# A change to a kernel

A Trainium2 kernel in raw Bass. Each change is traced through the code before it is run; then its result is given, and at the end why.

## The inputs

From the reference program:

~~~python
kernel_name = 'mk_cond_resid_d4_seqx_r8_704b70'
~~~

The reference program's inputs, by name, type and shape:

~~~text
x: float32 [8, 128, 512]
itok_B_0_7: int32 [8]
itok_B_0_2: int32 [8]
itok_Bx16_0_63: int32 [8, 16]
itok_B_207_1644: int32 [8]
itok_B_0_23: int32 [8]
L0_cond_W: float32 [512, 512]
L0_cond_Wr: float32 [8, 512]
L0_cond_A: float32 [8, 16, 512]
L0_cond_B: float32 [8, 512, 16]
L1_cond_W: float32 [512, 512]
L1_cond_lora_A: float32 [5, 512, 32]
L1_cond_lora_B_w: float32 [512, 32]
L2_cond_Wq: float32 [4096, 512]
L2_cond_Wk: float32 [1024, 512]
L2_cond_Wv: float32 [1024, 512]
L2_cond_Wo: float32 [512, 4096]
L2_cond_q_norm_w: float32 [128]
L2_cond_k_norm_w: float32 [128]
L2_cond_k_cache: float32 [64, 32, 8, 128]
L2_cond_v_cache: float32 [64, 32, 8, 128]
L3_cond_W: float32 [512, 512]
L3_cond_b: float32 [512]
L3_cond_lora_As: float32 [32, 512, 16]
L3_cond_lora_Bs: float32 [32, 16, 512]
~~~

## The kernel

This version passes the check below. Parts that the changes do not touch are left out, as marked.

~~~python
from contextlib import ExitStack
import numpy as np
import concourse.bass as bass
from concourse import mybir
FP32 = mybir.dt.float32
FP32R = mybir.dt.float32r
BF16 = mybir.dt.bfloat16
I32 = mybir.dt.int32
U32 = mybir.dt.uint32
ALU = mybir.AluOpType
ACT = mybir.ActivationFunctionType
B, T, DM = 8, 128, 512
P = 128
KC = DM // P
E, R0 = 8, 16
R1, R3 = 32, 16
HQ, HK, D = 32, 8, 128
REP = HQ // HK
PAGES, PSIZE, NPP = 64, 32, 16
L = NPP * PSIZE
NK = L + T
KT = NK // P
KCT = L // P
N_IT = HK * B
EPS = 1e-6
LANG_BIAS, SCALING0, SCALING1, SCALING3 = 5.0, 2.0, 0.5, 2.0
MASKED = -1e30
# ... lines 28 to 36 stand in the diff
C3 = float(np.float32(TWO_PI - C1 - C2))
ROUND = float(1.5 * 2**23)
PI_BELOW = float(np.float32(3.1415925))
def ge(eng, sem, value):
    if isinstance(value, int) and value <= 0:
        return
    eng.wait_ge(sem, value)
def wait_apart(eng, sem, value, passed):
    eng.wait_ge(sem, value)
    if not isinstance(value, int):
        eng.sem_inc(passed, 1)
def matmul3(pe, out, lhs, rhs, start, stop):
    pe.matmul(out, lhs[0], rhs[0], start=start, stop=False)
    pe.matmul(out, lhs[0], rhs[1], start=False, stop=False)
    return pe.matmul(out, lhs[1], rhs[0], start=False, stop=stop)
def f32(ap):
    return ap.bitcast(FP32)
def build(nc, x, xT, W, a1, b1, a3, b3, bcat0, bias3, kv_cache, table, q_w, k_w, inv_freq, ids, out):
    ctx = ExitStack()
    with ctx:
        def sb(name, shape, dt=FP32):
            return ctx.enter_context(nc.sbuf_tensor(name, shape, dt))
        def sem(name):
            return ctx.enter_context(nc.semaphore(name))
        resid = sb("resid", [P, B, DM])
        xTr = sb("xTr", [P, B, KC, T])
        WH = sb("WH", [P, 2 * WG], FP32R)
        WL = sb("WL", [P, 2 * WG], FP32R)
        Wraw = sb("Wraw", [P, WPIECE])
        ident = sb("ident", [P, P])
        tabs = sb("tabs", [P, B, 4, D])
        mask_all = sb("mask_all", [P, B, L], BF16)
        mask = sb("mask", [P, NK], BF16)
        adapters = sb("adapters", [P, B * KC * R1])
        adapter_rows = sb("adapter_rows", [P, 2 * B + 1], U32)
        select = sb("select", [P, 2, B])
        chosen = sb("chosen", [P, 2])
        key_rows = sb("key_rows", [P, N_IT * KCT], U32)
        rows = sb("rows", [P, KCT], U32)
        biasb = sb("biasb", [P, DM])
        neg_half = sb("neg_half", [P, 8])
        XH = sb("XH", [P, KC, T], FP32R)
        XL = sb("XL", [P, KC, T], FP32R)
        KV = sb("KV", [P, KT, 2 * D])
        VH = sb("VH", [P, KT, D], FP32R)
        VL = sb("VL", [P, KT, D], FP32R)
        KTH = sb("KTH", [P, NK], FP32R)
        KTL = sb("KTL", [P, NK], FP32R)
        QTH = sb("QTH", [P, REP * T], FP32R)
        QTL = sb("QTL", [P, REP * T], FP32R)
        rt1 = sb("rt1", [P, (REP + 1) * D])
        rt2 = sb("rt2", [P, (REP + 1) * D])
        roped = sb("roped", [P, (REP + 1) * D])
        knew = sb("knew", [P, D])
        S = sb("S", [P, REP, NK])
        PH = sb("PH", [P, 3, REP * T], FP32R)
        PL = sb("PL", [P, 3, REP * T], FP32R)
        OH = sb("OH", [P, REP * T], FP32R)
        OL = sb("OL", [P, REP * T], FP32R)
# ... lines 96 to 103 left out
        SP = [ctx.enter_context(nc.psum_tensor(f"SP{i}", [P, 1024], FP32)) for i in range(2)]
        PP = [ctx.enter_context(nc.psum_tensor(f"PP{i}", [P, 512], FP32)) for i in range(2)]
        MA = ctx.enter_context(nc.psum_tensor("MA", [P, 512], FP32))
        MB = ctx.enter_context(nc.psum_tensor("MB", [P, 512], FP32))
        def wcol(piece):
            return ((piece + NPIECE) % (2 * NPIECE)) * WPIECE
        passed = sem("passed")
        def piece_col(i):
            return ((i + 2 * NPIECE) % (2 * NPIECE)) * WPIECE
        def split(eng, hi, lo, src, hi_done, count):
            eng.tensor_scalar(hi, src, 1.0, 1.0, ALU.mult, ALU.mult).then_inc(hi_done, 1)
            wait_apart(eng, hi_done, count, passed)
            return eng.tensor_tensor(lo, src, f32(hi), ALU.subtract)
# ... lines 117 to 393 stand in the diff
        nc.gpsimd.indirect_dma_start(v["adapters"][:, b * n:(b + 1) * n], None, a_rows, bass.IndirectOffsetOnAxis(
            ap=v["adapter_rows"][:, layer * B + b:layer * B + b + 1], axis=0)).then_inc(loaded, 16)
    if layer:
        nc.gpsimd.indirect_dma_start(v["adapters"][:, B * n:B * n + DM], None, v["b3"], bass.IndirectOffsetOnAxis(
            ap=v["adapter_rows"][:, 2 * B:2 * B + 1], axis=0)).then_inc(loaded, 16)
def over_batches(eng, body):
    half = B // 2
    body(0, 0, 0)
    body(1, 1, half)
    with eng.Fori(1, half - 1) as m:
        body(2 * m, 0, m)
        body(2 * m + 1, 1, m + half)
    body(B - 2, 0, half - 1)
# ... lines 407 to 412 stand in the diff
    SP, PP, MT = v["SP"], v["PP"], (v["MA"], v["MB"])
    kv = v["KV"][:, :, :].rearrange("p a b -> p (a b)")
    S = v["S"]
    select = v["select"][:, layer, :]
    groups = B * rank // P
    n = KC * rank
# ... lines 419 to 421 left out
    Braw = v["adapters"][:, B * n:B * n + DM] if layer else kv[:, 0:DM]
    flat = lambda t: v[t][:, :, :].rearrange("p a b -> p (a b)")[:, 0:KC * P]
    hi_lo = [(v["QTH"][:, :], v["QTL"][:, :]), (flat("VH"), flat("VL"))][0:groups]
    A = [[t.rearrange("p (c r) -> p c r", c=KC) for t in pair] for pair in hi_lo]
    A4 = [[t.rearrange("p (c b r) -> p c b r", c=KC, b=per) for t in pair] for pair in hi_lo]
    BH, BL = v["PH"][:, 0, :], v["PL"][:, 0, :]
    X = [[t[:, :, :].rearrange("p c t -> p (c t)") for t in (XH, XL)], [v[t][:, 0:DM] for t in ("KTH", "KTL")]]
    xs = [S[:, u, 0:DM] for u in range(2)]
    y = [S[:, 2 + u, 0:DM] for u in range(2)]
# ... lines 431 to 439 stand in the diff
    def row(b):
        return resid[:, bass.ds(b, 1), :].rearrange("p a d -> p (a d)")
# ... lines 442 to 468 stand in the diff
                if exists(k - 2):
                    ge(act, xT_done, k - 1)
                    ge(act, y_done, k - 1)
                act.activation(xs[u], row(b), ACT.Copy).then_inc(x_copied, 1)
            def high_xT(k, u):
                act.wait_ge(xT_done, k + 1)
                ge(act, base_done, k - 1)
                act.activation(X[u][0], MT[u][:, :], ACT.Copy).then_inc(xT_high, 1)
            def high_low(k, u):
# ... lines 478 to 480 left out
                act.activation(low[u][0], PP[u][:, 0:T], ACT.Copy, scale=chosen[:, u:u + 1]).then_inc(low_high, 1)
            def keep_yT(k, u, b):
                act.wait_ge(yT_done, k + 1)
                act.activation(xTr[:, bass.ds(b, 1), :, :].rearrange("p a c t -> p (a c t)"), SP[u][:, DM:2 * DM],
                               ACT.Copy).then_inc(yT_kept, 1)
            def step(k, u, b):
                high_low(k, u)
# ... lines 488 to 496 stand in the diff
            for g in range(groups):
                act.activation(A4[g][0], Araw[g], ACT.Copy).then_inc(ab_high, 1)
            high_xT(0, 0)
            if not last_layer:
                act.wait_ge(b_loaded, 16 * per)
            act.activation(BH, Braw, ACT.Copy).then_inc(ab_high, 1)
# ... lines 503 to 506 left out
        def _(dve):
            def choose(k, u, b):
                dve.tensor_copy(chosen[:, u:u + 1], select[:, bass.ds(b, 1)]).then_inc(chosen_done, 1)
# ... lines 510 to 516 left out
            def add(k, u):
                dve.wait_ge(base_done, k + 1)
                if last_layer:
                    dve.wait_ge(x_biased, k + 1)
                    ge(dve, stored[u], 16 * (k // 2))
                else:
                    ge(dve, y_kept, k - 1)
                    ge(dve, yT_done, k - 1)
                    dve.wait_ge(x_copied, k + 1)
                dve.tensor_tensor(y[u], SP[u][:, 0:DM], xo[u] if last_layer else xs[u], ALU.add).then_inc(y_done, 1)
# ... lines 527 to 533 stand in the diff
            for g in range(groups):
                dve.wait_ge(ab_high, g + 1)
                dve.tensor_tensor(A4[g][1], Araw[g], f32(A4[g][0]), ALU.subtract).then_inc(ab_split, 1)
            low_xT(0, 0)
            dve.wait_ge(ab_high, groups + 1)
            dve.tensor_tensor(BL, Braw, f32(BH), ALU.subtract).then_inc(ab_split, 1)
            over_batches(dve, step)
        @block.tensor
        def _(pe):
# ... lines 543 to 554 left out
            def x_of(u, c):
                return X[u][0][:, c * T:(c + 1) * T], X[u][1][:, c * T:(c + 1) * T]
# ... lines 557 to 564 left out
            def times_w(k, u, chunks):
                if chunks[0] == 0:
                    ge(pe, y_done, k - 1)
                for c in chunks:
                    at = wbase + c * DM
                    matmul3(pe, SP[u][:, 0:DM], x_of(u, c), (WH[:, at:at + DM], WL[:, at:at + DM]), c == 0, False)
            def times_b(k, u):
                pe.wait_ge(low_split, k + 1)
                if isinstance(k, int) and k == 0:
                    pe.wait_ge(ab_split, groups + 1)
                matmul3(pe, SP[u][:, 0:DM], low[u], (BH, BL), False, True).then_inc(base_done, 1)
            def step(k, u, b):
                times_a(k, u)
                times_w(k, u, range(KC // 2))
                if exists(k + 1):
                    transpose_x(k + 1, 1 - u)
                times_w(k, u, range(KC // 2, KC))
                if not last_layer and exists(k - 1):
                    transpose_y(k - 1, 1 - u)
                times_b(k, u)
# ... lines 585 to 588 left out
def attention(nc, sem, v):
    (resid, xTr, XH, XL, WH, WL, Wraw, ident, tabs, mask_all, mask, KV, key_rows, rows, VH, VL, KTH, KTL, QTH, QTL, rt1, rt2,
     roped, knew, S, PH, PL, OH, OL, squares, ssq, var, rstd, mx, nbias, rsum, rinv, SP, PP, MA, MB,
     neg_half) = (v[k] for k in (
         "resid xTr XH XL WH WL Wraw ident tabs mask_all mask KV key_rows rows VH VL KTH KTL QTH QTL rt1 rt2 "
         "roped knew S PH PL OH OL squares ssq var rstd mx nbias rsum rinv SP PP MA MB neg_half").split())
    kv_cache, W = v["kv_cache"], v["W"]
# ... lines 596 to 610 left out
    with nc.Block() as block:
        @block.sync
        def _(sp):
            def load_piece(i):
                p = i + NPIECE
                sp.dma_start(Wraw[:, :], W[bass.ds(p // NPIECE, 1), :, bass.ds((p % NPIECE) * WPIECE, WPIECE)]
                             .rearrange("g p n -> p (g n)")).then_inc(w_loaded, 16)
# ... lines 618 to 748 left out
        def _(dve):
# ... lines 750 to 753 left out
            def rope_mults(j, at, n, src, table, read):
                wide = [P, n, D]
                x3 = src.rearrange("p (h d) -> p h d", h=n)
                for k, t in enumerate((rt1, rt2)):
                    last = dve.tensor_tensor(t[:, at:at + n * D].rearrange("p (h d) -> p h d", h=n), x3,
# ... lines 759 to 982 left out
def kernel(**inputs):
    import concourse.bacc as bacc
    from concourse.bass_utils import run_bass_kernel_spmd
    a = {k: np.asarray(x) for k, x in inputs.items()}
    def chunks(w):
# ... lines 988 to 994 stand in the diff
    W[HK + 1, :, W_BASE3:] = chunks(a["L3_cond_W"]).reshape(P, -1)
    for g in range(HK):
        rows = slice(g * REP * D, (g + 1) * REP * D)
        kv = np.concatenate([a["L2_cond_Wk"][g * D:(g + 1) * D], a["L2_cond_Wv"][g * D:(g + 1) * D]], 0)
        W[g + 1, :, W_Q:W_KV] = chunks(a["L2_cond_Wq"][rows]).reshape(P, -1)
# ... lines 1000 to 1029 left out
~~~

## The check

Each version is built for the chip and then run in the instruction-level simulator with its race detector on. The run must end, and the outputs must be finite and agree with the reference within bounds. A version can fail by a data race, a semaphore race, a deadlock, NaN or inf, wrong values, a read of memory that it has not written, or a refusal by the build. The simulator fills memory that was never written with NaN and refuses most reads of bytes that still belong to an earlier tile.

## Change 1, to the kernel above

~~~diff
--- before.py
+++ after.py
@@ -28,9 +28,9 @@
 WG = 5120
 NPIECE = 8
 WPIECE = WG // NPIECE
+AR = E * R0 + E
 W_Q, W_KV, W_O = 0, KC * REP * D, KC * (REP * D + 2 * D)
-W_BASE0, W_AR, W_BASE1, W_BASE3 = 0, KC * DM, W_O, W_O
-AR = E * R0 + E
+W_AR, W_BASE0, W_BASE1, W_BASE3 = 0, KC * AR, W_O, W_O
 TWO_PI = 2 * np.pi
 C1 = 6.28125
 C2 = float(np.float32(int((TWO_PI - C1) * 2.0**21) / 2.0**21))
@@ -117,277 +117,313 @@
         def low_part(lo, hi, src):
             return nc.gpsimd.tensor_tensor(lo, src, f32(hi), ALU.subtract)
         adapters1_in, adapters3_in = sem("adapters1_in"), sem("adapters3_in")
-        setup(nc, sem, locals())
         layer0(nc, sem, locals())
         lora_layer(nc, sem, locals(), "l1", 0, R1, W_BASE1 + WG, adapters1_in, 16 * B, None)
         attention(nc, sem, locals())
         lora_layer(nc, sem, locals(), "l3", 1, R3, W_BASE3, adapters3_in, 16 * (B + 1), out)
-def setup(nc, sem, v):
-    ident, tabs, mask_all, mask, neg_half, WH, WL, Wraw = (
-        v[k] for k in ("ident", "tabs", "mask_all", "mask", "neg_half", "WH", "WL", "Wraw"))
-    ang, turns, red = (v["S"][:, i, 0:B * D // 2].rearrange("p (b f) -> p b f", b=B) for i in range(3))
-    cosv = v["S"][:, 3, 0:B * D // 2].rearrange("p (b f) -> p b f", b=B)
-    sinv = v["rt2"][:, 0:B * D // 2].rearrange("p (b f) -> p b f", b=B)
-    redc = v["roped"][:, 0:B * D // 2].rearrange("p (b f) -> p b f", b=B)
-    keyno = v["rt1"][:, 0:L]
-    invf = v["knew"][:, 0:D // 2]
-    qw, kw = v["rt1"][:, 512:640], v["KV"][:, 0, 0:D]
-    seqi = v["KV"][:, 1, 0:B].bitcast(I32)
-    seqf, pos, tokno, key_in_page = (v["KV"][:, 2, 16 * i:16 * i + B] for i in range(4))
-    adapter_i = v["KV"][:, 1, 32:32 + 2 * B].bitcast(I32)
-    adapter_f, picked = v["KV"][:, 1, 64:64 + 2 * B], v["KV"][:, 1, 96:96 + B]
-    slot, batch_in_4 = (v["KV"][:, 1, 112 + 16 * i:112 + 16 * i + n] for i, n in ((0, 2), (1, B)))
-    b_row, batch_no = v["KV"][:, 1, 144:145], v["KV"][:, 1, 160:160 + B]
-    pages_i = v["KV"][:, 3, 0:B * KCT].bitcast(I32)
-    pages, first_rows = (v["KV"][:, 4, 32 * i:32 * i + B * KCT] for i in range(2))
-    loaded, w_loaded, const, w_high, w_low, step, sin_done, cos_done, tok_in, pages_in, rows_found = (
-        sem(f"setup_{n}") for n in ("loaded", "w_loaded", "const", "w_high", "w_low", "step", "sin", "cos", "tok", "pages", "rows"))
-    ids = v["ids"]
-    n_ids = 2 * B
+def layer0(nc, sem, v):
+    ident, tabs, mask_all, mask, neg_half, WH, WL, Wraw, resid, xTr, XH, XL, KV, S, select = (v[k] for k in (
+        "ident tabs mask_all mask neg_half WH WL Wraw resid xTr XH XL KV S select").split())
+    SP, PP, MT, rt1, rt2, roped, knew = v["SP"], v["PP"], (v["MA"], v["MB"]), v["rt1"], v["rt2"], v["roped"], v["knew"]
+    NH = E * R0
+    flat_tabs = tabs[:, :, :, :].rearrange("p b n d -> p (b n d)")
+    third = (KC * AR + KC * DM) // 2
+    ends = [0, third, 2 * third, 3 * third, 3 * third + WPIECE, WG]
+    part_raw = [flat_tabs[:, 0:third], flat_tabs[:, third:2 * third], flat_tabs[:, 2 * third:3 * third], Wraw[:, :],
+                v["adapters"][:, 0:ends[5] - ends[4]]]
+    w = WG
+    part_hi_lo = [(WH[:, w + ends[i]:w + ends[i + 1]], WL[:, w + ends[i]:w + ends[i + 1]]) for i in range(5)]
+    def pairs(t):
+        return t.rearrange("p (b f) -> p b f", b=B)
+    N2 = B * D // 2
+    ang, turns, red, cosv = (pairs(S[:, i, 0:N2]) for i in range(4))
+    Braw = S[:, :, N2:N2 + P]
+    sinv, redc = pairs(rt2[:, 0:N2]), pairs(roped[:, 0:N2])
+    keyno = rt1[:, 0:L]
+    invf = knew[:, 0:D // 2]
+    qw, kw = rt1[:, 512:640], KV[:, 0, 0:D]
+    ids_i, ids_f = KV[:, 1, 0:4 * B].bitcast(I32), KV[:, 1, 32:32 + 4 * B]
+    adapter_f, seqf, lang = ids_f[:, 0:2 * B], ids_f[:, 2 * B:3 * B], ids_f[:, 3 * B:4 * B]
+    picked, slot, b_row, batch_in_side, batch_no = (
+        KV[:, 1, 64 + 16 * i:64 + 16 * i + n] for i, n in enumerate((B, 2, 1, B, B)))
+    pos, tokno, key_in_page = (KV[:, 2, 16 * i:16 * i + B] for i in range(3))
+    pages_i = KV[:, 3, 0:B * KCT].bitcast(I32)
+    pages, first_rows = (KV[:, 4, 32 * i:32 * i + B * KCT] for i in range(2))
+    enum, lang_bias = rt2[:, 512:512 + B * E], roped[:, 512:512 + B * E]
+    all8 = lambda t: t.rearrange("p (b e) -> p b e", b=B)
+    small = [[KV[:, 0, 128 + 64 * u + 8 * i:136 + 64 * u + 8 * i] for i in range(8)] for u in range(2)]
+    diff, ediff, esum, w0, w1 = ([KV[:, 2, 128 + 8 * u + i:129 + 8 * u + i] for u in range(2)] for i in range(5))
+    hg = [KV[:, 3 + u, 128:128 + NH] for u in range(2)]
+    X = [[t[:, :, :].rearrange("p c t -> p (c t)") for t in (XH, XL)], [v[t][:, 0:DM] for t in ("KTH", "KTL")]]
+    H = [(v["OH"][:, u * NH:(u + 1) * NH], v["OL"][:, u * NH:(u + 1) * NH]) for u in range(2)]
+    BH, BL = v["PH"][:, 0, :], v["PL"][:, 0, :]
+    names = ("const ids_in invf_in norms_in x0T_in xT_in x_in pages_in b_in zeros part_high part_split b_high b_split "
+             "trig angles sines misc rows_found x_high x_split routed base logits top place diff exp index w0 w1 g gated hT "
+             "hT_high hT_split lora added").split()
+    (const, ids_in, invf_in, norms_in, x0T_in, xT_in, x_in, pages_in, b_in, zeros, part_high, part_split, b_high,
+     b_split, trig, angles, sines, misc, rows_found, x_high, x_split, routed, base_done, logits_done, top_done, place_done,
+     diff_done, exp_done, index_done, w0_done, w1_done, g_done, gated, hT_done, hT_high, hT_split, lora_done, added) = (
+         sem(f"l0_{n}") for n in names)
+    part_in = [sem(f"l0_part{i}_in") for i in range(5)]
+    N_CONST = 5 + P // PSIZE
+    exists = step_exists
+    def batch(t, b):
+        return t[:, bass.ds(b, 1), :].rearrange("p a d -> p (a d)")
+    def batch_xT(b):
+        return xTr[:, bass.ds(b, 1), :, :].rearrange("p a c t -> p (a c t)")
     with nc.Block() as block:
         @block.sync
         def _(sp):
+            sp.dma_start(ids_i, v["ids"].partition_broadcast(P)).then_inc(ids_in, 16)
+            for i in range(5):
+                sp.dma_start(part_raw[i], v["W"][0, :, ends[i]:ends[i + 1]]).then_inc(part_in[i], 16)
+                if i == 1:
+                    sp.dma_start(Braw, v["bcat0"].rearrange("k (a n) -> k a n", a=REP)).then_inc(b_in, 16)
             for q in range(P // PSIZE):
                 sp.dma_start(pages_i[q * PSIZE:(q + 1) * PSIZE, :], v["table"][q, :].partition_broadcast(PSIZE))\
                     .then_inc(pages_in, 16)
-            for i in range(NPIECE):
-                if i:
-                    sp.wait_ge(w_low, i)
-                sp.dma_start(Wraw[:, :], v["W"][0, :, i * WPIECE:(i + 1) * WPIECE]).then_inc(w_loaded, 16)
-            sp.wait_ge(w_loaded, 16 * NPIECE)
-            sp.wait_ge(pages_in, 16 * P // PSIZE)
         @block.scalar
         def _(act):
-            for dst, src in (
-                (seqi, ids[n_ids:n_ids + B].partition_broadcast(P)),
-                (invf, v["inv_freq"].partition_broadcast(P)),
-                (qw, v["q_w"].partition_broadcast(P)),
-                (kw, v["k_w"].partition_broadcast(P)),
-                (v["xTr"][:, :, :, :], v["xT"]),
-                (v["resid"][:, :, :], v["x"].rearrange("b t d -> t b d")),
-                (v["biasb"][:, :], v["bias3"].partition_broadcast(P)),
-                (adapter_i, ids[0:n_ids].partition_broadcast(P)),
-            ):
-                act.dma_start(dst, src).then_inc(loaded, 16)
-            act.wait_ge(step, 8)
-            act.activation(sinv, red, ACT.Sin).then_inc(sin_done, 1)
-            act.wait_ge(step, 12)
-            act.activation(cosv, redc, ACT.Sin).then_inc(cos_done, 1)
-            act.wait_ge(loaded, 16 * 8)
+            def high_x(k, u, b):
+                ge(act, base_done, k - 1)
+                act.activation(X[u][0], batch_xT(b), ACT.Copy).then_inc(x_high, 1)
+            def high_part(i):
+                act.wait_ge(part_in[i], 16)
+                act.activation(part_hi_lo[i][0], part_raw[i], ACT.Copy).then_inc(part_high, 1)
+            def high_h(k, u):
+                act.wait_ge(hT_done, k + 1)
+                ge(act, lora_done, k - 1)
+                act.activation(H[u][0], MT[u][:, 0:NH], ACT.Copy).then_inc(hT_high, 1)
+            def step(k, u, b):
+                if past_first(k) and exists(k + 1):
+                    high_x(k + 1, 1 - u, batch_after(u, b))
+                act.wait_ge(diff_done, k + 1)
+                act.activation(ediff[u], diff[u], ACT.Exp).then_inc(exp_done, 1)
+                if exists(k - 1):
+                    high_h(k - 1, 1 - u)
+            act.dma_start(invf, v["inv_freq"].partition_broadcast(P)).then_inc(invf_in, 16)
+            act.dma_start(xTr[:, 0, :, :], v["xT"][:, 0, :, :]).then_inc(x0T_in, 16)
+            act.dma_start(xTr[:, 1:B, :, :], v["xT"][:, 1:B, :, :]).then_inc(xT_in, 16)
+            act.wait_ge(x0T_in, 16)
+            high_x(0, 0, 0)
+            high_part(0)
+            high_part(1)
+            act.dma_start(resid[:, :, :], v["x"].rearrange("b t d -> t b d")).then_inc(x_in, 16)
+            for dst, src in ((qw, v["q_w"]), (kw, v["k_w"]), (v["biasb"][:, :], v["bias3"])):
+                act.dma_start(dst, src.partition_broadcast(P)).then_inc(norms_in, 16)
+            act.wait_ge(xT_in, 16)
+            high_x(1, 1, B // 2)
+            act.wait_ge(b_in, 16)
+            act.activation(BH.rearrange("p (a n) -> p a n", a=REP), Braw, ACT.Copy).then_inc(b_high, 1)
+            for i in range(2, 5):
+                high_part(i)
+            act.wait_ge(angles, 1)
+            act.activation(sinv, red, ACT.Sin).then_inc(sines, 1)
+            act.activation(cosv, redc, ACT.Sin).then_inc(sines, 1)
+            over_batches(act, step)
+            high_h(B - 1, 1)
+            act.wait_ge(norms_in, 48)
         @block.gpsimd
         def _(pool):
-            pool.iota(keyno, pattern=[[1, L]], base=0, channel_multiplier=0,
-                      allow_small_or_imprecise_dtypes=True).then_inc(const, 1)
-            pool.iota(tokno[:, 0:1], pattern=[[0, 1]], base=0, channel_multiplier=1,
-                      allow_small_or_imprecise_dtypes=True).then_inc(const, 1)
-            pool.iota(batch_no, pattern=[[1, B]], base=0, channel_multiplier=0,
-                      allow_small_or_imprecise_dtypes=True).then_inc(const, 1)
-            pool.iota(batch_in_4, pattern=[[0, B * R1 // P], [1, P // R1]], base=0, channel_multiplier=0,
-                      allow_small_or_imprecise_dtypes=True).then_inc(const, 1)
+            def iota(out, pattern, per_partition):
+                pool.iota(out, pattern=pattern, base=0, channel_multiplier=per_partition,
+                          allow_small_or_imprecise_dtypes=True).then_inc(const, 1)
+            iota(tokno[:, 0:1], [[0, 1]], 1)
+            iota(enum, [[0, B], [1, E]], 0)
+            iota(batch_no, [[1, B]], 0)
+            iota(batch_in_side, [[0, B * R1 // P], [1, P // R1]], 0)
+            iota(keyno, [[1, L]], 0)
             for q in range(P // PSIZE):
-                pool.wait_ge(const, 4 + q)
-                pool.iota(key_in_page[q * PSIZE:(q + 1) * PSIZE, 0:1], pattern=[[0, 1]], base=0, channel_multiplier=1,
-                          allow_small_or_imprecise_dtypes=True).then_inc(const, 1)
-            pool.wait_ge(const, 4 + P // PSIZE)
-            pool.memset(ident[:, :], 0.0).then_inc(tok_in, 1)
-            wait_apart(pool, tok_in, 1, v["passed"])
+                pool.wait_ge(const, 5 + q)
+                iota(key_in_page[q * PSIZE:(q + 1) * PSIZE, 0:1], [[0, 1]], 1)
+            pool.wait_ge(const, N_CONST)
+            pool.memset(ident[:, :], 0.0).then_inc(zeros, 1)
+            pool.wait_ge(zeros, 1)
             pool.affine_select(out=ident[:, :], in_=ident[:, :], compare_op=ALU.not_equal, fill=1.0, base=0,
-                               pattern=[[-1, P]], channel_multiplier=1)
+                               pattern=[[-1, P]], channel_multiplier=1).then_inc(zeros, 1)
             pool.memset(neg_half[:, :], -0.5)
             pool.memset(mask[:, :], 0.0)
-            for i in range(NPIECE):
-                wait_apart(pool, w_loaded, 16 * (i + 1), v["passed"])
-                c = v["wcol"](i)
-                v["split"](pool, WH[:, c:c + WPIECE], WL[:, c:c + WPIECE], Wraw[:, :], w_high, i + 1).then_inc(w_low, 1)
+            for i in range(2, 5):
+                wait_apart(pool, part_high, i + 1, v["passed"])
+                v["low_part"](part_hi_lo[i][1], part_hi_lo[i][0], part_raw[i]).then_inc(part_split, 1)
             pool.wait_ge(rows_found, 1)
+            pool.wait_ge(part_split, 5)
             load_adapters(nc, v, 0, v["a1"], R1, v["adapters1_in"])
+            pool.wait_ge(norms_in, 48)
+            pool.wait_ge(sines, 2)
+            full = [P, B, 2, D // 2]
+            for n, (t, norm) in enumerate(((cosv, qw), (sinv, qw), (cosv, kw), (sinv, kw))):
+                pool.tensor_tensor(tabs[:, :, n, :].rearrange("p b (a f) -> p b a f", a=2),
+                                   t.unsqueeze(2).broadcast_to(full),
+                                   norm.rearrange("p (a f) -> p a f", a=2).unsqueeze(1).broadcast_to(full), ALU.mult)
         @block.vector
         def _(dve):
-            count = [0]
-            def done(ins):
-                count[0] += 1
-                ins.then_inc(step, 1)
-                dve.wait_ge(step, count[0])
-            half = [P, B, D // 2]
-            dve.wait_ge(loaded, 16 * 8)
-            dve.wait_ge(const, 4 + P // PSIZE)
-            done(dve.tensor_copy(seqf, seqi))
-            done(dve.tensor_scalar(pos, seqf, tokno[:, 0:1], None, ALU.add))
-            done(dve.tensor_tensor(ang, pos.unsqueeze(2).broadcast_to(half), invf.unsqueeze(1).broadcast_to(half),
-                                   ALU.mult))
-            done(dve.tensor_scalar(turns, ang, float(1 / TWO_PI), ROUND, ALU.mult, ALU.add))
-            done(dve.tensor_scalar(turns, turns, ROUND, None, ALU.subtract))
-            done(dve.scalar_tensor_tensor(out=red, in0=turns, scalar=-C1, in1=ang, op0=ALU.mult, op1=ALU.add))
-            done(dve.scalar_tensor_tensor(out=ang, in0=turns, scalar=-C2, in1=red, op0=ALU.mult, op1=ALU.add))
-            done(dve.scalar_tensor_tensor(out=red, in0=turns, scalar=-C3, in1=ang, op0=ALU.mult, op1=ALU.add))
-            done(dve.tensor_scalar(redc, red, float(np.pi / 2), None, ALU.add))
-            done(dve.tensor_scalar(turns, redc, PI_BELOW, -TWO_PI, ALU.is_gt, ALU.mult))
-            done(dve.tensor_tensor(redc, redc, turns, ALU.add))
-            done(dve.tensor_scalar(redc, redc, PI_BELOW, -PI_BELOW, ALU.min, ALU.max))
-            dve.wait_ge(sin_done, 1)
-            dve.wait_ge(cos_done, 1)
-            full = [P, B, 2, D // 2]
-            for n, (trig, w) in enumerate(((cosv, qw), (sinv, qw), (cosv, kw), (sinv, kw))):
-                dve.tensor_tensor(tabs[:, :, n, :].rearrange("p b (a f) -> p b a f", a=2),
-                                  trig.unsqueeze(2).broadcast_to(full),
-                                  w.rearrange("p (a f) -> p a f", a=2).unsqueeze(1).broadcast_to(full), ALU.mult)
-            dve.wait_ge(pages_in, 16 * P // PSIZE)
-            done(dve.tensor_copy(pages, pages_i))
-            done(dve.tensor_scalar(first_rows, pages, float(PSIZE), key_in_page[:, 0:1], ALU.mult, ALU.add))
-            for g in range(HK):
-                dve.tensor_scalar(v["key_rows"][:, g * B * KCT:(g + 1) * B * KCT], first_rows,
-                                  float(g * PAGES * PSIZE), None, ALU.add)
-            select = v["select"]
-            done(dve.tensor_copy(adapter_f, adapter_i))
-            for i, r in enumerate((R1, R3)):
-                dve.tensor_scalar(slot[:, i:i + 1], tokno[:, 0:1], 1.0 / r, -(r - 1) / (2 * r), ALU.mult, ALU.add)
-            done(dve.tensor_scalar(v["adapter_rows"][:, 0:2 * B], adapter_f, float(P), tokno[:, 0:1], ALU.mult, ALU.add))
-            done(dve.tensor_scalar(slot, slot, ROUND, None, ALU.add))
-            done(dve.tensor_scalar(slot, slot, ROUND, None, ALU.subtract))
-            done(dve.tensor_scalar(select[:, 1, :], batch_no, slot[:, 1:2], None, ALU.is_equal))
-            dve.tensor_tensor_reduce(out=picked, in0=select[:, 1, :], in1=adapter_f[:, B:2 * B], scale=1.0, scalar=0.0,
-                                     op0=ALU.mult, op1=ALU.add, accum_out=b_row).then_inc(step, 1)
-            count[0] += 1
-            dve.wait_ge(step, count[0])
-            done(dve.tensor_scalar(b_row, b_row, slot[:, 1:2], None, ALU.subtract))
-            done(dve.tensor_scalar(v["adapter_rows"][:, 2 * B:2 * B + 1], b_row, float(R3), tokno[:, 0:1],
-                                   ALU.mult, ALU.add))
-            done(dve.tensor_scalar(select[:, 1, :], select[:, 1, :], SCALING3, None, ALU.mult))
-            done(dve.tensor_scalar(select[:, 0, :], batch_in_4, slot[:, 0:1], SCALING1, ALU.is_equal, ALU.mult))
-            dve.sem_inc(rows_found, 1)
+            count = {trig: 0, misc: 0}
+            def done(ins, chain):
+                count[chain] += 1
+                ins.then_inc(chain, 1)
+                dve.wait_ge(chain, count[chain])
+            def reduce_angles():
+                half = [P, B, D // 2]
+                dve.wait_ge(ids_in, 16)
+                dve.wait_ge(const, N_CONST)
+                done(dve.tensor_copy(ids_f, ids_i), trig)
+                done(dve.tensor_scalar(pos, seqf, tokno[:, 0:1], None, ALU.add), trig)
+                dve.wait_ge(invf_in, 16)
+                done(dve.tensor_tensor(ang, pos.unsqueeze(2).broadcast_to(half),
+                                       invf.unsqueeze(1).broadcast_to(half), ALU.mult), trig)
+                done(dve.tensor_scalar(turns, ang, float(1 / TWO_PI), ROUND, ALU.mult, ALU.add), trig)
+                done(dve.tensor_scalar(turns, turns, ROUND, None, ALU.subtract), trig)
+                done(dve.scalar_tensor_tensor(out=red, in0=turns, scalar=-C1, in1=ang, op0=ALU.mult, op1=ALU.add), trig)
+                done(dve.scalar_tensor_tensor(out=ang, in0=turns, scalar=-C2, in1=red, op0=ALU.mult, op1=ALU.add), trig)
+                done(dve.scalar_tensor_tensor(out=red, in0=turns, scalar=-C3, in1=ang, op0=ALU.mult, op1=ALU.add), trig)
+                done(dve.tensor_scalar(redc, red, float(np.pi / 2), None, ALU.add), trig)
+                done(dve.tensor_scalar(turns, redc, PI_BELOW, -TWO_PI, ALU.is_gt, ALU.mult), trig)
+                done(dve.tensor_tensor(redc, redc, turns, ALU.add), trig)
+                dve.tensor_scalar(red, red, PI_BELOW, -PI_BELOW, ALU.min, ALU.max)
+                dve.tensor_scalar(redc, redc, PI_BELOW, -PI_BELOW, ALU.min, ALU.max).then_inc(angles, 1)
+            def find_rows():
+                for i, r in enumerate((R1, R3)):
+                    last = dve.tensor_scalar(slot[:, i:i + 1], tokno[:, 0:1], 1.0 / r, -(r - 1) / (2 * r),
+                                             ALU.mult, ALU.add)
+                done(last, misc)
+                done(dve.tensor_scalar(slot, slot, ROUND, None, ALU.add), misc)
+                done(dve.tensor_scalar(slot, slot, ROUND, None, ALU.subtract), misc)
+                dve.tensor_scalar(select[:, 0, :], batch_in_side, slot[:, 0:1], SCALING1, ALU.is_equal, ALU.mult)
+                done(dve.tensor_scalar(select[:, 1, :], batch_no, slot[:, 1:2], None, ALU.is_equal), misc)
+                done(dve.tensor_tensor_reduce(out=picked, in0=select[:, 1, :], in1=adapter_f[:, B:2 * B], scale=1.0,
+                                              scalar=0.0, op0=ALU.mult, op1=ALU.add, accum_out=b_row), misc)
+                dve.tensor_scalar(select[:, 1, :], select[:, 1, :], SCALING3, None, ALU.mult)
+                done(dve.tensor_scalar(b_row, b_row, slot[:, 1:2], None, ALU.subtract), misc)
+                dve.tensor_scalar(v["adapter_rows"][:, 2 * B:2 * B + 1], b_row, float(R3), tokno[:, 0:1],
+                                  ALU.mult, ALU.add)
+                dve.tensor_scalar(v["adapter_rows"][:, 0:2 * B], adapter_f, float(P), tokno[:, 0:1],
+                                  ALU.mult, ALU.add).then_inc(rows_found, 1)
+                dve.wait_ge(pages_in, 16 * P // PSIZE)
+                done(dve.tensor_copy(pages, pages_i), misc)
+                done(dve.tensor_scalar(first_rows, pages, float(PSIZE), key_in_page[:, 0:1], ALU.mult, ALU.add), misc)
+                for g in range(HK):
+                    dve.tensor_scalar(v["key_rows"][:, g * B * KCT:(g + 1) * B * KCT], first_rows,
+                                      float(g * PAGES * PSIZE), None, ALU.add)
+                done(dve.tensor_tensor(all8(lang_bias), all8(enum), lang.unsqueeze(2).broadcast_to([P, B, E]),
+                                       ALU.is_equal), misc)
+                done(dve.tensor_scalar(lang_bias, lang_bias, LANG_BIAS, None, ALU.mult), misc)
+            def low_part_of(i):
+                dve.wait_ge(part_high, i + 1)
+                dve.tensor_tensor(part_hi_lo[i][1], part_raw[i], f32(part_hi_lo[i][0]), ALU.subtract)\
+                    .then_inc(part_split, 1)
+            def low_x(k, u, b):
+                dve.wait_ge(x_high, k + 1)
+                dve.tensor_tensor(X[u][1], batch_xT(b), f32(X[u][0]), ALU.subtract).then_inc(x_split, 1)
+            def choose(k, u, b):
+                logit, top, place, place_f = (small[u][i] for i in range(4))
+                dve.wait_ge(routed, k + 1)
+                dve.tensor_tensor(logit, PP[u][:, NH:AR], lang_bias[:, bass.ds(b * E, E)], ALU.add)\
+                    .then_inc(logits_done, 1)
+                wait_apart(dve, logits_done, k + 1, v["passed"])
+                dve.max(top, logit).then_inc(top_done, 1)
+                dve.wait_ge(top_done, k + 1)
+                dve.tensor_tensor(diff[u], top[:, 1:2], top[:, 0:1], ALU.subtract).then_inc(diff_done, 1)
+                wait_apart(dve, diff_done, k + 1, v["passed"])
+                dve.max_index(place.bitcast(U32), top, logit).then_inc(place_done, 1)
+                dve.wait_ge(place_done, k + 1)
+                dve.tensor_copy(place_f, place.bitcast(U32)).then_inc(index_done, 1)
+            def gate(k, u):
+                place_f, g0, g1 = (small[u][i] for i in (3, 4, 5))
+                dve.wait_ge(exp_done, k + 1)
+                dve.tensor_scalar(esum[u], ediff[u], 1.0, None, ALU.add).then_inc(w0_done, 1)
+                dve.wait_ge(w0_done, 2 * k + 1)
+                dve.reciprocal(w0[u], esum[u]).then_inc(w0_done, 1)
+                dve.wait_ge(index_done, k + 1)
+                dve.wait_ge(w0_done, 2 * k + 2)
+                dve.tensor_tensor(w1[u], w0[u], ediff[u], ALU.mult).then_inc(w1_done, 1)
+                dve.tensor_scalar(g0, enum[:, 0:E], place_f[:, 0:1], w0[u], ALU.is_equal, ALU.mult)
+                dve.wait_ge(w1_done, k + 1)
+                dve.tensor_scalar(g1, enum[:, 0:E], place_f[:, 1:2], w1[u], ALU.is_equal, ALU.mult).then_inc(g_done, 1)
+                dve.wait_ge(g_done, 2 * k + 1)
+                dve.tensor_tensor(g0, g0, g1, ALU.add).then_inc(g_done, 1)
+                dve.wait_ge(g_done, 2 * k + 2)
+                ge(dve, hT_done, k - 1)
+                dve.scalar_tensor_tensor(out=hg[u].rearrange("p (e r) -> p e r", e=E),
+                                         in0=PP[u][:, 0:NH].rearrange("p (e r) -> p e r", e=E), scalar=SCALING0,
+                                         in1=g0.unsqueeze(2).broadcast_to([P, E, R0]), op0=ALU.mult,
+                                         op1=ALU.mult).then_inc(gated, 1)
+            def low_h(k, u):
+                dve.wait_ge(hT_high, k + 1)
+                dve.tensor_tensor(H[u][1], MT[u][:, 0:NH], f32(H[u][0]), ALU.subtract).then_inc(hT_split, 1)
+            def add(k, u, b):
+                dve.wait_ge(lora_done, k + 1)
+                dve.tensor_tensor(batch(resid, b), SP[u][:, 0:DM], batch(resid, b), ALU.add).then_inc(added, 1)
+            def step(k, u, b):
+                choose(k, u, b)
+                if past_first(k) and exists(k + 1):
+                    low_x(k + 1, 1 - u, batch_after(u, b))
+                gate(k, u)
+                if exists(k - 1):
+                    low_h(k - 1, 1 - u)
+                    if isinstance(k, int) and k == 1:
+                        dve.wait_ge(x_in, 16)
+                    add(k - 1, 1 - u, batch_before(u, b))
+            reduce_angles()
+            low_x(0, 0, 0)
+            low_part_of(0)
+            low_part_of(1)
+            low_x(1, 1, B // 2)
+            dve.wait_ge(b_high, 1)
+            dve.tensor_tensor(BL.rearrange("p (a n) -> p a n", a=REP), Braw,
+                              f32(BH).rearrange("p (a n) -> p a n", a=REP), ALU.subtract).then_inc(b_split, 1)
+            find_rows()
+            over_batches(dve, step)
+            low_h(B - 1, 1)
+            add(B - 1, 1, B - 1)
             for b in range(B):
                 dve.tensor_scalar(mask_all[:, b, :], keyno, seqf[:, b:b + 1], MASKED, ALU.is_ge, ALU.mult)
-def layer0(nc, sem, v):
-    resid, xTr, XH, XL, WH, WL, Wraw, ident = (v[k] for k in ("resid", "xTr", "XH", "XL", "WH", "WL", "Wraw", "ident"))
-    SP, PP, MA, MB = v["SP"], v["PP"], v["MA"], v["MB"]
-    NH = E * R0
-    h_all = v["S"][:, :, :].rearrange("p a b -> p (a b)")[:, 0:B * NH].rearrange("p (b n) -> p b n", b=B)
-    logits = v["rt1"][:, 0:B * E].rearrange("p (b e) -> p b e", b=B)
-    small = v["rt2"]
-    onehot, gates, g2, top, idf, enum = (
-        small[:, 64 * i:64 * i + B * E].rearrange("p (b e) -> p b e", b=B) for i in range(6))
-    topi = v["roped"][:, 0:B * E].bitcast(U32).rearrange("p (b e) -> p b e", b=B)
-    lang_i = v["roped"][:, 64:64 + B].bitcast(I32)
-    lang, diff, ediff, esum, w0, w1 = (v["roped"][:, 128 + 16 * i:128 + 16 * i + B] for i in range(6))
-    hg = v["knew"]
-    BH, BL = v["PH"][:, 0, :], v["PL"][:, 0, :]
-    Braw = v["KV"][:, :, :].rearrange("p a b -> p (a b)")[:, 0:DM]
-    HH, HL = v["OH"][:, 0:NH], v["OL"][:, 0:NH]
-    names = ("x_high", "x_split", "w_loaded", "w_high", "w_low", "base_done", "read", "loaded", "b_high", "b_split",
-             "enum", "step", "exp", "gated", "hT", "hT_high", "hT_split", "lora_done", "added")
-    (x_high, x_split, w_loaded, w_high, w_low, base_done, read, loaded, b_high, b_split,
-     enum_done, step, exp_done, gated, hT_done, hT_high, hT_split, lora_done, added) = (sem(f"l0_{n}") for n in names)
-    n_ids = 2 * B
-    w = WG
-    with nc.Block() as block:
-        @block.sync
-        def _(sp):
-            sp.dma_start(lang_i, v["ids"][n_ids + B:n_ids + 2 * B].partition_broadcast(P)).then_inc(loaded, 16)
-            sp.dma_start(Braw, v["bcat0"]).then_inc(loaded, 16)
-            for i in range(NPIECE):
-                if i:
-                    sp.wait_ge(w_low, i)
-                sp.dma_start(Wraw[:, :], v["W"][1, :, i * WPIECE:(i + 1) * WPIECE]).then_inc(w_loaded, 16)
-            sp.wait_ge(loaded, 32)
-        @block.gpsimd
-        def _(pool):
-            pool.iota(enum, pattern=[[0, B], [1, E]], base=0, channel_multiplier=0,
-                      allow_small_or_imprecise_dtypes=True).then_inc(enum_done, 1)
-            wait_apart(pool, loaded, 32, v["passed"])
-            v["split"](pool, BH, BL, Braw, b_high, 1).then_inc(b_split, 1)
-            with pool.Fori(0, B) as b:
-                wait_apart(pool, x_high, b + 1, v["passed"])
-                v["low_part"](XL[:, :, :], XH[:, :, :], xTr[:, bass.ds(b, 1), :, :]).then_inc(x_split, 1)
-                wait_apart(pool, w_high, b + 1, v["passed"])
-                v["low_part"](WL[:, bass.ds(b * WPIECE, WPIECE)], WH[:, bass.ds(b * WPIECE, WPIECE)], Wraw[:, :])\
-                    .then_inc(w_low, 1)
         @block.tensor
         def _(pe):
-            with pe.Fori(0, B) as b:
-                pe.wait_ge(x_split, b + 1)
-                pe.wait_ge(read, 2 * b)
+            def x_of(u, c):
+                return X[u][0][:, c * T:(c + 1) * T], X[u][1][:, c * T:(c + 1) * T]
+            def route(k, u):
+                pe.wait_ge(x_split, k + 1)
+                ge(pe, gated, k - 1)
                 for c in range(KC):
-                    base = w + W_BASE0 + c * DM
-                    matmul3(pe, SP[0][:, 0:DM], (XH[:, c, :], XL[:, c, :]), (WH[:, base:base + DM], WL[:, base:base + DM]),
-                            c == 0, c == KC - 1)
-                for c in range(KC):
-                    ar = w + W_AR + c * AR
-                    last = matmul3(pe, SP[1][:, 0:AR], (XH[:, c, :], XL[:, c, :]), (WH[:, ar:ar + AR], WL[:, ar:ar + AR]),
-                                   c == 0, c == KC - 1)
-                last.then_inc(base_done, 1)
-            pe.wait_ge(b_split, 1)
-            with pe.Fori(0, B) as b:
-                pe.wait_ge(gated, b + 1)
-                pe.transpose(PP[0][:, 0:P], hg[:, :], ident[:, :]).then_inc(hT_done, 1)
-                pe.wait_ge(hT_split, b + 1)
-                pe.wait_ge(added, b)
-                matmul3(pe, SP[0][:, 0:DM], (HH, HL), (BH, BL), True, True).then_inc(lora_done, 1)
-        @block.scalar
-        def _(act):
-            with act.Fori(0, B) as b:
-                act.wait_ge(base_done, b)
-                act.activation(XH[:, :, :].rearrange("p c t -> p (c t)"),
-                               xTr[:, bass.ds(b, 1), :, :].rearrange("p a c t -> p (a c t)"), ACT.Copy)\
-                    .then_inc(x_high, 1)
-                act.wait_ge(w_loaded, 16 * b + 16)
-                act.activation(WH[:, bass.ds(b * WPIECE, WPIECE)], Wraw[:, :], ACT.Copy).then_inc(w_high, 1)
-            act.wait_ge(step, 5)
-            act.activation(ediff, diff, ACT.Exp).then_inc(exp_done, 1)
-            with act.Fori(0, B) as b:
-                act.wait_ge(hT_done, b + 1)
-                act.activation(HH, PP[0][:, 0:P], ACT.Copy).then_inc(hT_high, 1)
-        @block.vector
-        def _(dve):
-            with dve.Fori(0, B) as b:
-                dve.wait_ge(base_done, b + 1)
-                row = resid[:, bass.ds(b, 1), :].rearrange("p a d -> p (a d)")
-                dve.tensor_tensor(row, SP[0][:, 0:DM], row, ALU.add).then_inc(read, 1)
-                hl = h_all[:, bass.ds(b, 1), :].rearrange("p a d -> p (a d)")
-                dve.tensor_copy(hl, SP[1][:, 0:NH])
-                dve.tensor_copy(logits[:, bass.ds(b, 1), :].rearrange("p a d -> p (a d)"), SP[1][:, NH:AR])\
-                    .then_inc(read, 1)
-            dve.wait_ge(read, 2 * B)
-            dve.wait_ge(loaded, 32)
-            dve.wait_ge(enum_done, 1)
-            count = [0]
-            def done(ins):
-                count[0] += 1
-                ins.then_inc(step, 1)
-                dve.wait_ge(step, count[0])
-            all8 = [P, B, E]
-            done(dve.tensor_copy(lang, lang_i))
-            done(dve.tensor_tensor(onehot, enum, lang.unsqueeze(2).broadcast_to(all8), ALU.is_equal))
-            done(dve.scalar_tensor_tensor(out=logits, in0=onehot, scalar=LANG_BIAS, in1=logits, op0=ALU.mult,
-                                          op1=ALU.add))
-            for b in range(B):
-                ins = dve.max(top[:, b, :], logits[:, b, :])
-            done(ins)
-            done(dve.tensor_tensor(diff, top[:, :, 1], top[:, :, 0], ALU.subtract))
-            for b in range(B):
-                ins = dve.max_index(topi[:, b, :], top[:, b, :], logits[:, b, :])
-            done(ins)
-            dve.tensor_copy(idf, topi)
-            dve.wait_ge(exp_done, 1)
-            done(dve.tensor_scalar(esum, ediff, 1.0, None, ALU.add))
-            done(dve.reciprocal(w0, esum))
-            done(dve.tensor_tensor(w1, w0, ediff, ALU.mult))
-            dve.tensor_tensor(gates, enum, idf[:, :, 0:1].broadcast_to(all8), ALU.is_equal)
-            done(dve.tensor_tensor(g2, enum, idf[:, :, 1:2].broadcast_to(all8), ALU.is_equal))
-            done(dve.tensor_tensor(gates, gates, w0.unsqueeze(2).broadcast_to(all8), ALU.mult))
-            done(dve.tensor_tensor(g2, g2, w1.unsqueeze(2).broadcast_to(all8), ALU.mult))
-            done(dve.tensor_tensor(gates, gates, g2, ALU.add))
-            done(dve.tensor_scalar(gates, gates, SCALING0, None, ALU.mult))
-            with dve.Fori(0, B) as b:
-                dve.wait_ge(hT_done, b)
-                dve.tensor_tensor(hg[:, :].rearrange("p (e r) -> p e r", e=E),
-                                  h_all[:, bass.ds(b, 1), :].rearrange("p a (e r) -> p (a e) r", e=E),
-                                  gates[:, bass.ds(b, 1), :].rearrange("p a e -> p (a e)").unsqueeze(2)
-                                  .broadcast_to([P, E, R0]), ALU.mult).then_inc(gated, 1)
-                dve.wait_ge(hT_high, b + 1)
-                dve.tensor_tensor(HL, PP[0][:, 0:P], f32(HH), ALU.subtract).then_inc(hT_split, 1)
-                dve.wait_ge(lora_done, b + 1)
-                row = resid[:, bass.ds(b, 1), :].rearrange("p a d -> p (a d)")
-                dve.tensor_tensor(row, SP[0][:, 0:DM], row, ALU.add).then_inc(added, 1)
+                    at = w + W_AR + c * AR
+                    last = matmul3(pe, PP[u][:, 0:AR], x_of(u, c), (WH[:, at:at + AR], WL[:, at:at + AR]), c == 0,
+                                   c == KC - 1)
+                last.then_inc(routed, 1)
+            def times_w(k, u, chunks):
+                if chunks[0] == 0:
+                    ge(pe, added, k - 1)
+                for c in chunks:
+                    at = w + W_BASE0 + c * DM
+                    last = matmul3(pe, SP[u][:, 0:DM], x_of(u, c), (WH[:, at:at + DM], WL[:, at:at + DM]), c == 0, False)
+                if chunks[-1] == KC - 1:
+                    last.then_inc(base_done, 1)
+            def transpose_h(k, u):
+                pe.wait_ge(gated, k + 1)
+                ge(pe, hT_split, k - 1)
+                if isinstance(k, int) and k == 0:
+                    pe.wait_ge(zeros, 2)
+                pe.transpose(MT[u][:, 0:NH], hg[u], ident[:, :]).then_inc(hT_done, 1)
+            def times_b(k, u):
+                pe.wait_ge(hT_split, k + 1)
+                if isinstance(k, int) and k == 0:
+                    pe.wait_ge(b_split, 1)
+                matmul3(pe, SP[u][:, 0:DM], H[u], (BH, BL), False, True).then_inc(lora_done, 1)
+            def step(k, u, b):
+                if isinstance(k, int) and k == 0:
+                    pe.wait_ge(part_split, 1)
+                route(k, u)
+                if isinstance(k, int) and k == 0:
+                    pe.wait_ge(part_split, 2)
+                times_w(k, u, range(KC // 2))
+                if exists(k - 1):
+                    transpose_h(k - 1, 1 - u)
+                times_w(k, u, range(KC // 2, KC))
+                if exists(k - 1):
+                    times_b(k - 1, 1 - u)
+            over_batches(pe, step)
+            transpose_h(B - 1, 1)
+            times_b(B - 1, 1)
 def load_adapters(nc, v, layer, a_rows, rank, loaded):
     n = KC * rank
     for b in range(B):
@@ -407,6 +443,12 @@
     body(B - 1, 1, B - 1)
 def step_exists(k):
     return not isinstance(k, int) or 0 <= k < B
+def past_first(k):
+    return not isinstance(k, int) or k > 0
+def batch_after(u, b):
+    return b + B // 2 if u == 0 else b - B // 2 + 1
+def batch_before(u, b):
+    return b + B // 2 - 1 if u == 0 else b - B // 2
 def lora_layer(nc, sem, v, name, layer, rank, wbase, loaded, n_loads, out):
     resid, xTr, XH, XL, WH, WL, ident, chosen = (
         v[k] for k in ("resid", "xTr", "XH", "XL", "WH", "WL", "ident", "chosen"))
@@ -431,9 +473,11 @@
     xo = [kv[:, u * DM:(u + 1) * DM] for u in range(2)]
     low = [(v["OH"][:, u * T:(u + 1) * T], v["OL"][:, u * T:(u + 1) * T]) for u in range(2)]
     names = ("ab_high", "ab_split", "x_copied", "x_biased", "xT", "xT_high", "xT_split", "low", "chosen",
-             "low_high", "low_split", "base", "y", "yT", "yT_kept", "y_kept", "stored0", "stored1", "b_loaded")
+             "low_high", "low_split", "base", "y", "yT", "yT_kept", "y_kept", "stored0", "stored1", "b_loaded",
+             "w_loaded", "w_high", "w_split")
     (ab_high, ab_split, x_copied, x_biased, xT_done, xT_high, xT_split, low_done, chosen_done,
-     low_high, low_split, base_done, y_done, yT_done, yT_kept, y_kept, stored0, stored1, b_loaded) = (sem(f"{name}_{m}") for m in names)
+     low_high, low_split, base_done, y_done, yT_done, yT_kept, y_kept, stored0, stored1, b_loaded, w_loaded,
+     w_high, w_split) = (sem(f"{name}_{m}") for m in names)
     stored = stored0, stored1
     last_layer = out is not None
     exists = step_exists
@@ -442,27 +486,36 @@
     with nc.Block() as block:
         @block.sync
         def _(sp):
-            def step(k, u, b):
+            def load_piece(k, u, b):
+                ge(sp, w_split, k)
+                sp.dma_start(v["Wraw"][:, :], v["W"][1, :, bass.ds(k * WPIECE, WPIECE)]).then_inc(w_loaded, 16)
+            def store(k, u, b):
                 sp.wait_ge(y_done, k + 1)
                 sp.dma_start(out[bass.ds(b, 1), :, :].rearrange("a t d -> (a t) d"), y[u])\
                     .then_inc(stored[u], 16)
             if last_layer:
-                over_batches(sp, step)
+                over_batches(sp, store)
                 for u in range(2):
                     sp.wait_ge(stored[u], 16 * B // 2)
             else:
                 for q in range(per):
                     sp.dma_start(Braw[q * rank:(q + 1) * rank, :], v["b1"]).then_inc(b_loaded, 16)
+                over_batches(sp, load_piece)
         @block.gpsimd
         def _(pool):
             def keep(k, u, b):
                 wait_apart(pool, y_done, k + 1, v["passed"])
                 pool.tensor_copy(row(b), y[u]).then_inc(y_kept, 1)
+            def split_and_keep(k, u, b):
+                wait_apart(pool, w_high, k + 1, v["passed"])
+                at = bass.ds(k * WPIECE, WPIECE)
+                v["low_part"](WL[:, at], WH[:, at], v["Wraw"][:, :]).then_inc(w_split, 1)
+                keep(k, u, b)
             def add_bias(k, u, b):
                 if exists(k - 2):
                     wait_apart(pool, y_done, k - 1, v["passed"])
                 pool.tensor_tensor(xo[u], row(b), v["biasb"][:, :], ALU.add).then_inc(x_biased, 1)
-            over_batches(pool, add_bias if last_layer else keep)
+            over_batches(pool, add_bias if last_layer else split_and_keep)
         @block.scalar
         def _(act):
             def copy_x(k, u, b):
@@ -488,9 +541,12 @@
                 if exists(k + 1):
                     high_xT(k + 1, 1 - u)
                 if not last_layer and exists(k - 1):
-                    keep_yT(k - 1, 1 - u, b + B // 2 - 1 if u == 0 else b - B // 2)
+                    keep_yT(k - 1, 1 - u, batch_before(u, b))
                 if exists(k + 2):
                     copy_x(k + 2, u, b + 1)
+                if not last_layer:
+                    act.wait_ge(w_loaded, 16 * k + 16)
+                    act.activation(WH[:, bass.ds(k * WPIECE, WPIECE)], v["Wraw"][:, :], ACT.Copy).then_inc(w_high, 1)
             copy_x(0, 0, 0)
             copy_x(1, 1, B // 2)
             act.wait_ge(loaded, n_loads)
@@ -527,7 +583,7 @@
             def step(k, u, b):
                 low_low(k, u)
                 if exists(k + 1):
-                    choose(k + 1, 1 - u, b + B // 2 if u == 0 else b - B // 2 + 1)
+                    choose(k + 1, 1 - u, batch_after(u, b))
                     low_xT(k + 1, 1 - u)
                 add(k, u)
             choose(0, 0, 0)
@@ -988,7 +1044,7 @@
         return w.T.reshape(-1, P, w.shape[0]).transpose(1, 0, 2)
     f = np.float32
     W = np.zeros((HK + 2, P, WG), f)
-    W[0, :, W_BASE0:W_AR] = chunks(a["L0_cond_W"]).reshape(P, -1)
+    W[0, :, W_BASE0:W_BASE0 + KC * DM] = chunks(a["L0_cond_W"]).reshape(P, -1)
     ar = np.concatenate([a["L0_cond_A"].reshape(E * R0, DM), a["L0_cond_Wr"]], 0)
     W[0, :, W_AR:W_AR + KC * AR] = chunks(ar).reshape(P, -1)
     W[0, :, W_BASE1:] = chunks(a["L1_cond_W"]).reshape(P, -1)
~~~

### Trace

1. Hunks in order.
- Constants: `AR` moves up; `W_AR, W_BASE0 = 0, KC * AR` reorders group 0 of `W`.
- `setup` is removed and merged into `layer0`. It touches WH/WL columns 5120 to 10239, raw parts in `tabs`, `Wraw` and `adapters`, small fields in KV, S, rt1, rt2, roped and knew, banks of SP, PP, MA and MB, and new `l0_*` semaphores.
- Helpers `past_first`, `batch_after` and `batch_before` are added.
- `lora_layer` gains `w_loaded`, `w_high` and `w_split`, and loads `W[1]` during l1.
- The host packing follows the new offsets.

2. Layout. `AR` = 128 + 8 = 136, `KC * AR` = 544 and `KC * DM` = 2048, so `third` = 2592 / 2 = 1296. `ends` = 0, 1296, 2592, 3888, 4528, 5120. The raw parts need 3888 of the 4096 columns of `tabs`, 640 of `Wraw`, and 592 of the 1024 of `adapters`. Router weights at 0:544 lie in part 0. Base chunk c=1 is 1056:1568 and crosses into part 1. `W_BASE1` = 3072 lies in parts 2 to 4. Host slices are 0:544, 544:2592 and 3072:5120. Sizes agree.

3. Small fields. `Braw = S[:, :, 512:640]` fits NK = 640. `enum` and `lang_bias` at 512:576 fit the 640 columns of rt2 and roped, beyond `sinv` and `redc`. The `small` tiles for u=1 use KV[0] 192:256, beyond `kw` 0:128. `diff` to `w1` use KV[2] 128 to 140 and slightly on, beyond `pos` and its neighbours. `hg` uses KV[3] and KV[4] 128:256, while page fields stay below 64. Index fields in KV[1] end at 136. No overlap.

4. Are the staging buffers freed before reuse? `pool.wait_ge(part_split, 5)` stands before `load_adapters` and before the `tabs` products. Five increments exist in all, so 5 means every part has been read by its subtraction, and each subtraction waits for its ACT copy. Closed.

5. Who increments `part_split`? DVE runs `low_part_of(0)` and `low_part_of(1)`, each ending in `.then_inc(part_split, 1)`. Pool runs `for i in range(2, 5)` with `v["low_part"](...).then_inc(part_split, 1)`. PE at k=0 executes `pe.wait_ge(part_split, 1)` before `route` and `pe.wait_ge(part_split, 2)` before `times_w`. These values are meant to stand for parts 0 and 1. Can Pool's part 2 supply the first increment?

6. Pool's first split waits for `part_high` >= 3. ACT produces 1 and 2 with parts 0 and 1, then issues DMAs, waits `xT_in`, runs `high_x(1, 1, 4)`, waits `b_in`, copies B, and runs `high_part(2)`. For k=1, `ge(act, base_done, 0)` is dropped. None of these waits depends on a DVE instruction, so ACT can reach `part_high` = 3 whatever DVE has done. Pool's earlier work (iotas, memset, select) waits only on `const` and `zeros`, both its own.

7. DVE meanwhile first runs `reduce_angles()`, with waits on `ids_in`, `const` and `invf_in` and about a dozen chained operations of up to 512 columns, then `low_x(0, 0, 0)`, and only then part 0. If it is slow, Pool's part 2 takes `part_split` from 0 to 1 while WL part 0 has not been written.

8. Does another PE wait close it? `route(0)` also waits `x_split` >= 1, incremented by `low_x(0, 0, 0)`. That precedes `low_part_of(0)` on DVE, so it says nothing about part 0. `ge(pe, gated, -1)` is empty. PE could then read `WL[:, at:at + AR]` at 5120 onward before DVE's write. The second wait is alike: DVE part 0 plus Pool part 2 give 2 with part 1 unsplit. The Trainium skill's overview states that engines run in parallel and synchronize only through semaphores, so nothing orders the DVE increments before Pool's.

9. Pipeline at k=0, 1, 4, 7 for deadlock. PE k=1: `route(1)`, half of `times_w`, then `transpose_h(0)` waits `gated` >= 1. DVE's `gate(0)` needs `exp_done` 1, which ACT gives after `diff_done` 1, and `choose(0)` needs only `routed` 1. At k=1 ACT begins with `high_x(2)`, needing `base_done` 1 from k=0. At k=4 `low_x(5)` waits x_high 6, whose ACT copy waits `base_done` 4, from step 3. At k=7 no next x is made, and the tail drains h for 7. No cycle.

10. PSUM and buffer reuse. `route(k)` into PP[u] waits `gated` k-1, the last reader. `times_w` waits `added` k-1 for SP[u]. MT[u] waits `hT_split` k-1. H[u] rewriting waits `lora_done` k-1. hg[u] waits `hT_done` k-1. `diff[u]` follows the earlier `exp_done` on DVE. These close with the two-step distance.

11. Batch indices: k=0 to 7 gives 0, 4, 1, 5, 2, 6, 3, 7. `batch_after(0, b)` = b+4 and `batch_after(1, b)` = b-3; `batch_before(0, b)` = b+3 and `batch_before(1, b)` = b-4. For k=4, b=2: next 6, before 5. Correct. `x_in` is awaited before the first add.

12. l1 weight load: `Wraw` reload waits `w_split` >= k, Pool waits `w_high` k+1, ACT waits `w_loaded` 16(k+1). WH 0:5120 is written while l1 reads 8192:10240. Every count there has one incrementing queue, unlike `part_split`.

13. Forecast: memory layout, indices and pipeline hold. The fault is that PE's waits for `part_split` 1 and 2 can be met by Pool's increments in place of DVE's. The resulting unordered WL access is its consequence, so a semaphore race is the first expected report, with a data race on WL as the alternative. The timing may hide stale values, but not the missing order.

Verdict before the run: it fails with a semaphore race (chance of passing: 12 in 100).

### Result

The version failed with a semaphore race.

~~~text
SemaphoreRace: Pool (I-186) increments semaphore 114:l0_part_split from 2 to 3 and is not ordered after PE (I-567)'s wait for it >= 1, which can be met by DVE (I-255) (incremented it to 1) and also by this update: on hardware the wait may pass after either.
~~~

## Trying a fix

Steps 5 to 8 found this fault: Pool (I-186) raises l0_part_split from 2 to 3, unordered after PE (I-567)'s wait for >= 1, which DVE (I-255) should meet. Pool's three parts need a semaphore of their own, and Pool's wait for 5 must become waits for 2 and 3.

~~~diff
--- before.py
+++ after.py
@@ -158,8 +158,8 @@
     H = [(v["OH"][:, u * NH:(u + 1) * NH], v["OL"][:, u * NH:(u + 1) * NH]) for u in range(2)]
     BH, BL = v["PH"][:, 0, :], v["PL"][:, 0, :]
-    names = ("const ids_in invf_in norms_in x0T_in xT_in x_in pages_in b_in zeros part_high part_split b_high b_split "
+    names = ("const ids_in invf_in norms_in x0T_in xT_in x_in pages_in b_in zeros part_high part_split late_split b_high b_split "
              "trig angles sines misc rows_found x_high x_split routed base logits top place diff exp index w0 w1 g gated hT "
              "hT_high hT_split lora added").split()
-    (const, ids_in, invf_in, norms_in, x0T_in, xT_in, x_in, pages_in, b_in, zeros, part_high, part_split, b_high,
+    (const, ids_in, invf_in, norms_in, x0T_in, xT_in, x_in, pages_in, b_in, zeros, part_high, part_split, late_split, b_high,
      b_split, trig, angles, sines, misc, rows_found, x_high, x_split, routed, base_done, logits_done, top_done, place_done,
      diff_done, exp_done, index_done, w0_done, w1_done, g_done, gated, hT_done, hT_high, hT_split, lora_done, added) = (
@@ -246,7 +246,8 @@
             for i in range(2, 5):
                 wait_apart(pool, part_high, i + 1, v["passed"])
-                v["low_part"](part_hi_lo[i][1], part_hi_lo[i][0], part_raw[i]).then_inc(part_split, 1)
+                v["low_part"](part_hi_lo[i][1], part_hi_lo[i][0], part_raw[i]).then_inc(late_split, 1)
             pool.wait_ge(rows_found, 1)
-            pool.wait_ge(part_split, 5)
+            pool.wait_ge(part_split, 2)
+            pool.wait_ge(late_split, 3)
             load_adapters(nc, v, 0, v["a1"], R1, v["adapters1_in"])
             pool.wait_ge(norms_in, 48)
~~~

Only DVE now raises part_split, part 0 before part 1, so PE's waits for 1 and 2 name the parts that it reads. Pool still waits for all five splits before it overwrites the adapters and tabs. The patch needs one more semaphore; the numbering near 114 likely leaves room, though attention's count is left out. A second fault hidden by the first is the larger risk; none was found in the printed pipeline. Chance of passing: 80 in 100.

The patched version passed the check.

The run confirms that `late_split` removes the reported race and that no second fault hides behind it in the simulator; the patched version was not run on a chip. It cures the fault and gives up no overlap. The cause says that Pool's wait for 5 "must become waits for 2 and 3", but the 2 is not needed: `pool.wait_ge(rows_found, 1)` already follows DVE's two splits. No printed place needs the same mend.

## Why change 1 failed

The rule that decides is the message's: an increment that a wait did not count must not be able to meet it. Such an increment is safe when it is ordered after the wait, or after the increments that the wait counted; Pool's had neither order.

Before the change, Pool alone split the pieces and raised `w_low`, in the block of `setup`. PE read WL only in later blocks, from that of `layer0` on, so it needed no count of pieces.

A chip could be harmed. The Trainium skill's overview says engines run in parallel and synchronize only through semaphores, so PE could read WL at part 0 or 1 before DVE wrote it (not run).

The trace in hindsight. Steps 5 to 8 decided it and hold. The result settles that the checker reports the ambiguous wait rather than the WL access that step 13 held as the alternative. The message names only the wait for 1; the wait for 2 in step 8 is unreported, and the same edit removes its cause. The patched version's pass agrees, within the simulator, with steps 9 to 12 on deadlock, reuse, batch indices and the l1 weight load.

To carry over. When a change splits a run of pieces between two engines that increment one semaphore, check each wait below the total: is the other engine's increment ordered after the wait, or after the increments that the wait counted? Either order is enough. When counters are then separated, check what the old combined total also ordered.
